# A change to a kernel

A Trainium2 kernel in raw Bass. Each change is traced through the code before it is run; then its result is given, and at the end why.

## The inputs

The reference program's inputs, by name, type and shape:

~~~text
L0_attn_x: float32 [8, 1024, 128]
L0_attn_w_qkv: float32 [128, 384]
L0_attn_w_out: float32 [128, 128]
L0_ffn_gate_w: float32 [128, 8]
L0_ffn_w1: float32 [8, 128, 512]
L0_ffn_b1: float32 [8, 512]
L0_ffn_w2: float32 [8, 512, 128]
L0_ffn_b2: float32 [8, 128]
L1_attn_norm1_scale: float32 [128]
L1_attn_norm2_scale: float32 [128]
L1_attn_w_qkv: float32 [128, 384]
L1_attn_w_out: float32 [128, 128]
L1_attn_w_gate: float32 [128, 128]
L1_attn_b_gate: float32 [128]
L1_attn_pos_bias: float32 [38, 16]
L1_attn_w_ffn_gate: float32 [128, 352]
L1_attn_w_ffn_up: float32 [128, 352]
L1_attn_w_ffn_down: float32 [352, 128]
L1_attn_offsets: int32 [38]
L1_ffn_routing_token: float32 [128]
L1_ffn_light_gamma: float32 [128]
L1_ffn_light_w1: float32 [128, 64]
L1_ffn_light_b1: float32 [64]
L1_ffn_light_w2: float32 [64, 128]
L1_ffn_light_b2: float32 [128]
L1_ffn_heavy_gamma: float32 [128]
L1_ffn_heavy_w1: float32 [128, 512]
L1_ffn_heavy_b1: float32 [512]
L1_ffn_heavy_w2: float32 [512, 128]
L1_ffn_heavy_b2: float32 [128]
~~~

## The kernel

This version passes the check below. Parts that the changes do not touch are left out, as marked.

~~~python
from contextlib import ExitStack
import math
import concourse.bass as bass
from concourse import mybir
F32 = mybir.dt.float32
BF16 = mybir.dt.bfloat16
I32 = mybir.dt.int32
ACT = mybir.ActivationFunctionType
ALU = mybir.AluOpType
AX = mybir.AxisListType
P = 128
B, S, D = 8, 1024, 128
T = B * S
H, HD = 16, 8
# ... lines 15 to 17 left out
GW = GT * P
NG = T // GW
HG = 4
NHG = H // HG
SPLIT_ROWS = 6 * HD
PAD_ROWS = 96
ALL_ROWS = PAD_ROWS + 3
# ... lines 25 to 27 left out
NE, FF = 8, 512
NOFF = 38
WINDOW = 256
WB = WINDOW // P + 1
# ... lines 32 to 35 left out
class Count:
    def __init__(self, sem, per, credits=0):
        self.sem, self.per, self.credits, self.base, self.c = sem, per, credits, 0, 0
    def start(self, n):
        self.base, self.c = (n + self.credits) * self.per, 0
# ... lines 41 to 43 left out
    def wait(self, eng):
        eng.wait_ge(self.sem, self.base + self.c)
    def wait_apart(self, eng, divider):
        wait_apart(eng, divider, (self.sem, self.base + self.c))
    def end(self):
# ... lines 49 to 57 left out
    def sb(self, name, shape, dt=F32):
        return self.ctx.enter_context(self.nc.sbuf_tensor(f"{self.name}_{name}", shape, dt))
# ... lines 60 to 63 left out
def wait_apart(eng, divider, *waits):
    for sem, value in waits:
        eng.wait_ge(sem, value)
    eng.sem_inc(divider, 1)
# ... lines 68 to 71 left out
def emit_identity(nc, eng, ident, sem):
    eng.memset(ident[:, :], 0.0).then_inc(sem, 1)
    eng.wait_ge(sem, 1)
    eng.affine_select(out=ident[:, :], in_=ident[:, :], compare_op=ALU.not_equal, fill=1.0, base=0,
# ... lines 76 to 105 left out
def qkv_phase(nc, sem, name, x_dram, w_qkv, q_scale, qd, kd, vd, norm_scale=None):
    rms = norm_scale is not None
    with Phase(nc, name) as ph:
# ... lines 109 to 120 left out
        parts = [[[ph.sb(f"part{s}{a}{j}", [P, GW], BF16) for j in range(3)] for a in range(2)] for s in range(2)]
# ... lines 122 to 126 left out
        setup, divider = sem("setup"), sem("divider")
# ... lines 128 to 149 left out
        def _(g):
# ... lines 151 to 154 left out
            with g.Fori(0, NG // 2) as i:
                for s in range(2):
# ... lines 157 to 160 left out
                    rc.end()
        @block.sync
        def _(sp):
# ... lines 164 to 170 left out
            def store(i, s):
                n = 2 * i + s
                sp.wait_ge(split_chain, (n + 1) * SPLIT_STEPS)
                for a, (dst, which) in enumerate(((qd, Q_PARTS), (kd, K_PARTS))):
                    for blk, part in enumerate(which):
                        sp.dma_start(dst[:, blk * HD:(blk + 1) * HD, bass.ds(n * GW, GW)],
                                     parts[s][a][part][:, :]).then_inc(parts_stored[s], 16)
# ... lines 178 to 189 left out
        def _(v):
# ... lines 191 to 196 left out
            def stats(i, s):
# ... lines 198 to 200 left out
                sc0.end()
            def norm(i, s):
# ... lines 203 to 212 left out
                ch.end()
            def split(i, s):
# ... lines 215 to 218 left out
                for a in range(2):
                    sc.inc(nc.vector.tensor_tensor(rest[s][a][:, :], ps_q[s][a][:, :], parts[s][a][0][:, :],
                                                   ALU.subtract))
                sc.wait(v)
                for a in range(2):
                    sc.inc(nc.vector.tensor_copy(parts[s][a][1][:, :], rest[s][a][:, :]))
                sc.wait(v)
                nc.vector.tensor_tensor(parts[s][0][2][:, :], rest[s][0][:, :], parts[s][0][1][:, :], ALU.subtract)
                sc.inc(nc.vector.tensor_tensor(parts[s][1][2][:, :], rest[s][1][:, :], parts[s][1][1][:, :],
                                               ALU.subtract))
                sc.end()
# ... lines 230 to 243 left out
        def _(a_):
# ... lines 245 to 247 left out
            with a_.Fori(0, NG // 2) as i:
                for s in range(2):
                    n = 2 * i + s
                    a_.wait_ge(t_done, n + 3)
                    a_.wait_ge(v_done, n + 1)
                    if rms:
                        nc.scalar.activation(xnT[s][:, :], ps_t[s][:, :], ACT.Copy, scale=nscale[:, 0:1])\
                            .then_inc(xnT_ready, 1)
                    else:
                        nc.scalar.activation(xnT[s][:, :], ps_t[s][:, :], ACT.Copy).then_inc(xnT_ready, 1)
                    a_.wait_ge(parts_stored[s], NSTORE * (i + 1))
                    for a in range(2):
                        a_.wait_ge(qk_done, 2 * n + a + 1)
                        nc.scalar.activation(parts[s][a][0][:, :], ps_q[s][a][:, :], ACT.Copy).then_inc(high_ready, 1)
                    a_.wait_ge(v_done, n + 3)
                    a_.wait_ge(v_stored[s], 16 * (i + 1))
                    nc.scalar.activation(v_out[s][:, :, :], ps_v[s][:, :].rearrange("p (t c) -> p t c", t=GT),
                                         ACT.Copy).then_inc(v_copied, 1)
                    a_.wait_ge(v_copied, n + 3)
                    a_.dma_start(rows_of(vd, n), v_out[s][:, :, :]).then_inc(v_stored[s], 16)
            for s in range(2):
                a_.wait_ge(v_stored[s], 16 * (NG // 2 + 1))
        @block.tensor
        def _(t_):
            t_.sem_inc(t_done, 2)
            t_.sem_inc(v_done, 2)
            for s in range(2):
                t_.sem_inc(v_stored[s], 16)
                t_.sem_inc(parts_stored[s], NSTORE)
            t_.wait_ge(setup, 2)
            t_.wait_ge(w_scaled, 1)
            def transposes(n, s):
                t_.wait_ge(norm_chain, (n + 3) * KN)
                t_.wait_ge(xnT_ready, n + 1)
                for t in range(GT):
                    last = nc.tensor.transpose(ps_t[s][:, t * P:(t + 1) * P], xr[s][:, t, :], ident[:, :])
                last.then_inc(t_done, 1)
            def products(n, s, i):
                t_.wait_ge(xnT_ready, n + 3)
                t_.wait_ge(parts_stored[s], NSTORE * (i + 1))
                for a in range(2):
                    nc.tensor.matmul(ps_q[s][a][:, :], w[:, a * D:(a + 1) * D], xnT[s][:, :], start=True, stop=True)\
                        .then_inc(qk_done, 1)
                t_.wait_ge(v_copied, n + 1)
                for t in range(GT):
                    last = nc.tensor.matmul(ps_v[s][:, t * D:(t + 1) * D], xnT[s][:, t * P:(t + 1) * P],
                                            w[:, 2 * D:3 * D], start=True, stop=True)
                last.then_inc(v_done, 1)
            transposes(0, 0)
            with t_.Fori(0, NG // 2 - 1) as i:
                transposes(2 * i + 1, 1)
                products(2 * i, 0, i)
                transposes(2 * i + 2, 0)
                products(2 * i + 1, 1, i)
            transposes(NG - 1, 1)
            products(NG - 2, 0, NG // 2 - 1)
            products(NG - 1, 1, NG // 2 - 1)
class Attention:
    def __init__(self, causal):
        self.causal = causal
        self.tiles = []
        for qb in range(TB):
            if not causal:
                k0 = max(0, qb - WB + 1)
                self.tiles += [(h, qb, k0 * P, (qb + 1 - k0) * P, True) for h in range(HG)]
            elif qb < 4:
                self.tiles += [(h, qb, 0, (qb + 1) * P, True) for h in range(HG)]
            else:
                self.tiles += [(h, qb, 0, 4 * P, False) for h in range(HG)]
                self.tiles += [(h, qb, 4 * P, (qb - 3) * P, True) for h in range(HG)]
        self.slots = []
        if causal:
            for half in range(2):
                for kb in range(4 * half + 4):
                    q0 = max(512 * half, P * kb)
                    for pair in range(2):
                        self.slots.append((kb, pair, q0, 512 * (half + 1) - q0))
        else:
            for kb in range(TB):
                q0 = kb * P
                for pair in range(2):
                    self.slots.append((kb, pair, q0, min(WB * P, S - q0)))
        self.masked = [k for k, (kb, _, q0, _) in enumerate(self.slots) if causal and q0 == kb * P]
        self.bank_end = [max(k for k, sl in enumerate(self.slots) if self.banks(sl)[b]) for b in range(2)]
# ... lines 332 to 340 stand in the diff
        done = 0
        for j, t in enumerate(self.tiles):
            at = first + room * done / total
            which, at = (self.late, at) if at < whole else (self.early, at - whole)
            which[max(k for k in range(self.n_slots) if starts[k] <= at)].append(j)
            done += t[3]
    @staticmethod
    def banks(slot):
        _, _, q0, n = slot
        out = []
        for b in range(2):
            lo, hi = max(q0, 512 * b), min(q0 + n, 512 * (b + 1))
# ... lines 353 to 362 stand in the diff
    NGR = B * NHG
    ML = 4
    with Phase(nc, name) as ph:
        Q = [ph.sb(f"Q{g}", [P, HG, S], BF16) for g in range(NHG)]
# ... lines 367 to 373 stand in the diff
        part_max = ph.sb("part_max", [P, HG])
        mx = ph.sb("mx", [P, HG, TB])
        mrest = ph.sb("mrest", [P, HG * TB])
        mparts = ph.sb("mparts", [P, 3, HG * TB], BF16)
        mT = ph.sb("mT", [3 * HG * TB, P], BF16)
        ident = ph.sb("ident", [P, P])
        identb = ph.sb("identb", [P, P], BF16)
        if causal:
            mask = ph.sb("mask", [P, 512])
        else:
            tab_k = ph.sb("tab_k", [P, H, WB * P])
            tab_q = ph.sb("tab_q", [P, H, WB * P])
            raw = [ph.sb(f"raw{s}", [P, H // 2, WB * P]) for s in range(2)]
            raw_loaded = [sem(f"raw_loaded{s}") for s in range(2)]
        ps1 = [ph.ps(f"ps1{s}") for s in range(2)]
        ps2 = [ph.ps(f"ps2{s}", [P, 2, 512]) for s in range(2)]
# ... lines 390 to 396 stand in the diff
        v_loaded = sem("v_loaded")
        v_spread = sem("v_spread")
        t1_done = sem("t1_done")
        t1_read = sem("t1_read")
        m_chain = sem("m_chain")
        m_sent = [sem(f"m_sent{g}") for g in range(NHG)]
        s2_done = sem("s2_done")
        s2_read = sem("s2_read")
        exp_done = sem("exp_done")
        masked = sem("masked")
        pv_done = sem("pv_done")
        o_copied = sem("o_copied")
        oT_done = sem("oT_done")
        o_chain = sem("o_chain")
# ... lines 411 to 421 stand in the diff
                        sp.wait_ge(tabs, i - 1)
                    sp.dma_start(raw[half][:, :, :], shifted_rows((bias_k, bias_q)[src], half * H // 2, H // 2))\
# ... lines 424 to 429 stand in the diff
                        .then_inc(qk_loaded[g], 16)
            def load_v(b):
                sp.wait_ge(v_spread, NHG * (b + 1))
                sp.dma_start(v_in[:, :, :], vd[bass.ds(b * S, S), :].rearrange("(t p) c -> p t c", p=P))\
                    .then_inc(v_loaded, 16)
            def store(b):
                sp.wait_ge(o_chain, 4 * (NHG * b + NHG) + 4)
                sp.dma_start(att_dram[bass.ds(b * S, S), :].rearrange("(t p) c -> p t c", p=P), att[:, :, :])\
                    .then_inc(att_stored, 16)
            def body(b, first=False, last=False):
                for g in range(NHG):
                    n = NHG * b + g
                    sp.wait_ge(t1_read, (n + 1) * TILES + 2)
                    for part in range(3):
                        sp.dma_start(Q[g][PAD_ROWS + part:PAD_ROWS + part + 1, :, :].rearrange("r h t -> r (h t)"),
                                     mT[part * HG * TB:(part + 1) * HG * TB, :]).then_inc(m_sent[g], 16)
                    if g == NHG - 1 and not last:
                        load_v(b + 1)
                    if not (last and g >= 1):
                        load(n + 3, b + (g + 3) // NHG, (g + 3) % NHG)
                    if g == 0 and not first:
                        store(b - 1)
            load(0, 0, 0)
            load_v(0)
            load(1, 0, 1)
            load(2, 0, 2)
            body(0, first=True)
            with sp.Fori(1, B - 1) as b:
                body(b)
            body(B - 1, last=True)
            store(B - 1)
            sp.wait_ge(att_stored, 16 * (B + 1))
        @block.gpsimd
        def _(g_):
            g_.sem_inc(v_spread, NHG)
            emit_identity(nc, g_, ident, setup)
            g_.memset(V[0][:, :, :, :], 0.0)
            g_.memset(V[1][:, :, :, :], 0.0).then_inc(setup, 1)
            g_.wait_ge(setup, 3)
            g_.memset(V[0][:, :, :, HD:HD + 1], 1.0)
            g_.memset(V[1][:, :, :, HD:HD + 1], 1.0).then_inc(setup, 1)
            if causal:
                g_.memset(mask[:, :], 0.0).then_inc(tabs, 1)
# ... lines 473 to 478 stand in the diff
                    n = NHG * b + g
                    wait_apart(g_, divider, (pv_done, NSL * (n + 3)))
                    nc.gpsimd.tensor_copy(V[g % 2][:, :, :, 0:HD],
                                          v_in[:, :, g * HG * HD:(g + 1) * HG * HD]
# ... lines 483 to 489 stand in the diff
        @block.scalar
        def _(a_):
            a_.sem_inc(exp_done, 2)
            if not causal:
                for i, (src, half) in enumerate(TABLE_PARTS):
                    a_.wait_ge(raw_loaded[half], 16 * (i // 2 + 1))
                    nc.scalar.activation((tab_k, tab_q)[src][:, half * H // 2:(half + 1) * H // 2, :],
                                         backwards(raw[half], H // 2), ACT.Copy).then_inc(tabs, 1)
            def copy_o(n, bank):
                a_.wait_ge(pv_done, NSL * (n + 4) + plan.bank_end[bank] + 1)
                a_.wait_ge(oT_done, 2 * n + bank + 1)
                nc.scalar.activation(O[bank][:, :], psO[bank][:, :], ACT.Copy).then_inc(o_copied, 1)
            def group(n, first=False):
                for k, (kb, pair, q0, w) in enumerate(plan.slots):
                    if causal:
# ... lines 505 to 517 stand in the diff
                for g in range(1, NHG + 1):
                    group(NHG * b + g)
            for g in range(1, NHG):
                group(NHG * (B - 1) + g)
            copy_o(NGR - 1, 1)
        @block.vector
        def _(v):
# ... lines 525 to 536 stand in the diff
            mc = Count(m_chain, ML)
            def tile(n, g, j):
                h, qb, k0, w, with_mask = plan.tiles[j]
                wait_apart(v, divider, (t1_done, n * TILES + j + 1))
                src = ps1[j % 2]
                if not with_mask:
                    nc.vector.tensor_reduce(part_max[:, h:h + 1], src[:, 0:w], AX.X, ALU.max).then_inc(t1_read, 1)
                    return
                start = part_max[:, h:h + 1] if causal and k0 else 3 * MASKED
                table = mask[:, 512 - w:512] if causal else tab_q[:, g * HG + h, WB * P - w:WB * P]
                nc.vector.tensor_tensor_reduce(out=src[:, 0:w], in0=src[:, 0:w], in1=table, scale=1.0, scalar=start,
                                               op0=ALU.add, op1=ALU.max, accum_out=mx[:, h, qb:qb + 1])\
                    .then_inc(t1_read, 1)
            def maxima(n):
                mc.start(n)
                v.wait_ge(t1_read, n * TILES + NTL + 2)
                m2 = mx[:, :, :].rearrange("p h t -> p (h t)")
                mc.inc(nc.vector.tensor_scalar(mparts[:, 0, :], m2, -1.0, None, ALU.mult))
                mc.wait(v)
                mc.inc(nc.vector.scalar_tensor_tensor(out=mrest[:, :], in0=m2, scalar=-1.0, in1=mparts[:, 0, :],
                                                      op0=ALU.mult, op1=ALU.subtract))
                mc.wait(v)
                mc.inc(nc.vector.tensor_copy(mparts[:, 1, :], mrest[:, :]))
                mc.wait(v)
                mc.inc(nc.vector.tensor_tensor(mparts[:, 2, :], mrest[:, :], mparts[:, 1, :], ALU.subtract))
                mc.end()
            def copy_maxima(n, b, g):
                v.wait_ge(t1_done, n * TILES + NTL + 2)
                if g > 0:
                    v.wait_ge(m_sent[g - 1], 48 * (b + 1))
                elif not (isinstance(b, int) and b == 0):
                    v.wait_ge(m_sent[NHG - 1], 48 * b)
                nc.vector.tensor_copy(mT[:, :], psT[0:3 * HG * TB, :]).then_inc(t1_read, 2)
# ... lines 570 to 578 stand in the diff
                if g == 0 and bank == 0:
                    v.wait_ge(att_stored, 16 * (b + 1))
                src = psO[bank][:, :].rearrange("p (t h e) -> p t h e", t=GT, h=HG)
                nc.vector.reciprocal(rec[bank][:, :, :, :], src[:, :, :, HD:HD + 1]).then_inc(o_chain, 1)
                v.wait_ge(o_chain, 4 * (n + 1) + 2 * bank + 1)
                nc.vector.tensor_tensor(att[:, GT * bank:GT * (bank + 1), g * HG * HD:(g + 1) * HG * HD]
                                        .rearrange("p t (h d) -> p t h d", d=HD),
                                        src[:, :, :, 0:HD], rec[bank][:, :, :, :].to_broadcast([P, GT, HG, HD]),
                                        ALU.mult).then_inc(o_chain, 1)
            def group(this, nxt, later, prev):
# ... lines 589 to 604 stand in the diff
                    tile(0, 0, j)
                maxima(0)
                copy_maxima(0, 0, 0)
                for j in range(sum(map(len, plan.late))):
                    tile(1, 1, j)
            walk(plan, B, group, before, after=lambda: norm(NGR - 1, B - 1, NHG - 1, 1), fori=v.Fori)
        @block.tensor
        def _(t_):
            t_.sem_inc(pv_done, 4 * NSL)
            t_.sem_inc(oT_done, 2)
            t_.wait_ge(setup, NSET)
            t_.wait_ge(identb_ready, 1)
            def tile(n, b, g, j):
                h, qb, k0, w, _ = plan.tiles[j]
                if j == 0:
                    t_.wait_ge(qk_loaded[g], 32 * (b + 1))
                t_.wait_ge(t1_read, n * TILES + j + 1)
                nc.tensor.matmul(ps1[j % 2][:, 0:w], Q[g][0:PAD_ROWS, h, qb * P:(qb + 1) * P],
                                 K[g][0:PAD_ROWS, h, k0:k0 + w], start=True, stop=True).then_inc(t1_done, 1)
            def turn_maxima(n):
                t_.wait_ge(m_chain, ML * (n + 1))
# ... lines 626 to 641 stand in the diff
                    t_.wait_ge(masked, n * NMASK + plan.masked.index(k) + 2)
                else:
                    t_.wait_ge(exp_done, n * NSL + k + 4)
                if k == 0:
                    t_.wait_ge(v_spread, n + NHG + 1)
                for bank in range(2):
                    if k == plan.bank_start[bank]:
                        t_.wait_ge(o_chain, 4 * n + 2 * (bank + 1))
                for bank, part in enumerate(plan.banks(plan.slots[k])):
                    if part is None:
                        continue
# ... lines 653 to 659 stand in the diff
            def turn_outputs(n, bank):
                t_.wait_ge(o_copied, 2 * n + bank + 1)
                for t in range(GT):
                    last = nc.tensor.transpose(psO[bank][:, t * P:(t + 1) * P], O[bank][:, t * P:(t + 1) * P],
                                               ident[:, :])
                last.then_inc(oT_done, 1)
# ... lines 666 to 685 stand in the diff
                turn_maxima(0)
# ... lines 687 to 693 stand in the diff
def walk(plan, n_seq, group, before, after, fori):
    def at(b, g):
        if g < 0:
            return (NHG * b + g, b - 1, NHG + g)
        return (NHG * b + g, b + g // NHG, g % NHG)
    def step(b, g, end=None, first=False):
        nxt, later = [at(b, g + i) if end is None or g + i < end else None for i in (1, 2)]
        group(at(b, g), nxt, later, None if first else at(b, g - 1))
    before()
    step(0, 0, first=True)
    with fori(0, n_seq - 1) as b:
        for g in range(1, NHG + 1):
            step(b, g)
    for g in range(1, NHG):
        step(n_seq - 1, g, end=NHG)
    after()
def skewed(fori, count, stages):
    most = max(lag for _, lag in stages)
    first = most + most % 2
    def step(half, r, fixed):
        for fn, lag in stages:
            s = (r - lag) % 2
            n = 2 * (half + (r - lag - s) // 2) + s
            if not fixed or 0 <= n < count:
                fn(n, s)
    for j in range(first):
        step(j // 2, j % 2, True)
    with fori(first // 2, count // 2) as i:
        for r in range(2):
            step(i, r, False)
    for j in range(count, count + most):
        step(j // 2, j % 2, True)
def uses(n, s):
    return (n - s) // 2 + 1 if isinstance(n, int) else (n + (2 - s)) // 2
def mix_phase(nc, sem, x_dram, att_dram, w_out, gate_w, x1_dram, xn_dram, onehot_all, weight_all):
    with Phase(nc, "mix") as ph:
        def two(name, shape, dt=F32):
            return [ph.sb(f"{name}{s}", shape, dt) for s in range(2)]
        x_in, a_in = two("x", [P, GT, D]), two("a", [P, GT, D])
        aT, x1, xn, xnT = two("aT", [P, GW]), two("x1", [P, GT, D]), two("xn", [P, GT, D]), two("xnT", [P, GW])
        st, mv, rstd = two("st", [P, GT, 6]), two("mv", [P, GT, 2]), two("rstd", [P, GT])
        top, diff, ex = two("top", [P, GT, 1]), two("diff", [P, GT, NE]), two("ex", [P, GT, NE])
        tot, pick, best = two("tot", [P, GT, 1]), two("pick", [P, GT, NE]), two("best", [P, GT, 1])
        wo, gw = ph.sb("wo", [P, D]), ph.sb("gw", [P, NE])
        ident, power = ph.sb("ident", [P, P]), ph.sb("power", [P, GT])
        order_i, order = ph.sb("order_i", [P, GT, NE], I32), ph.sb("order", [P, GT, NE])
        psA, psO, psT, psR = [[ph.ps(f"{k}{s}") for s in range(2)] for k in "AOTR"]
        setup, weights = sem("setup"), sem("weights")
        divider = sem("divider")
        in_loaded = [sem(f"in_loaded{s}") for s in range(2)]
        aT_done, aT_copied, out_done = sem("aT_done"), sem("aT_copied"), sem("out_done")
        norm_chain, rstd_chain, apply_done = sem("norm_chain"), sem("rstd_chain"), sem("apply_done")
        xT_done, xT_copied, logits_done = sem("xT_done"), sem("xT_copied"), sem("logits_done")
        diff_chain, ex_done, pick_chain = sem("diff_chain"), sem("ex_done"), sem("pick_chain")
        stored = [sem(f"stored{s}") for s in range(2)]
        NST = 1 + STATS_STEPS
        NPICK = 5
        block = ph.block()
        @block.sync
        def _(sp):
            for s in range(2):
                sp.sem_inc(stored[s], 32)
            sp.dma_start(wo[:, :], w_out).then_inc(weights, 16)
            sp.dma_start(gw[:, :], gate_w).then_inc(weights, 16)
            def load(n, s):
                sp.wait_ge(norm_chain, (n + 1) * NST)
                sp.wait_ge(aT_done, n + 1)
                sp.dma_start(x_in[s][:, :, :], rows_of(x_dram, n)).then_inc(in_loaded[s], 16)
                sp.dma_start(a_in[s][:, :, :], rows_of(att_dram, n)).then_inc(in_loaded[s], 16)
            def store(n, s):
                sp.wait_ge(apply_done, n + 3)
                sp.dma_start(rows_of(x1_dram, n), x1[s][:, :, :]).then_inc(stored[s], 16)
                sp.dma_start(rows_of(xn_dram, n), xn[s][:, :, :]).then_inc(stored[s], 16)
            skewed(sp.Fori, NG, [(store, 2), (load, 0)])
            for s in range(2):
                sp.wait_ge(stored[s], 32 * (NG // 2 + 1))
        @block.gpsimd
        def _(g):
            emit_identity(nc, g, ident, setup)
            g.memset(power[:, :], -0.5).then_inc(setup, 1)
# ... lines 774 to 777 left out
            def rstds(n, s):
# ... lines 779 to 781 left out
                rc.end()
# ... lines 783 to 799 left out
        def _(v):
# ... lines 801 to 807 left out
            def residual(n, s):
# ... lines 809 to 816 left out
                ch.end()
# ... lines 818 to 823 left out
            def logits(n, s):
# ... lines 825 to 832 left out
                dc.end()
            def choose(n, s):
# ... lines 835 to 845 left out
                pc.end()
# ... lines 847 to 878 left out
SORTED_TILES = (T + NE * (P - 1)) // P + 1
SORTED_TILES += SORTED_TILES % 2
def place_phase(nc, sem, onehot_all, place_all, expert_row):
    with Phase(nc, "place") as ph:
        before = ph.sb("before", [P, P])
# ... lines 884 to 890 left out
        tiles_i, tiles = ph.sb("tiles_i", [P, SORTED_TILES], I32), ph.sb("tiles", [P, SORTED_TILES])
        count = ph.sb("count", [P, NE, 1])
        over = ph.sb("over", [P, NE, NT])
        blocks, end = ph.sb("blocks", [P, NE]), ph.sb("end", [P, NE])
# ... lines 895 to 899 left out
        setup, ready, counted, chain = sem("setup"), sem("ready"), sem("counted"), sem("chain")
        block = ph.block()
        @block.gpsimd
        def _(g):
# ... lines 904 to 910 left out
            g.tensor_copy(tiles[:, :], tiles_i[:, :])
# ... lines 912 to 920 left out
        def _(v):
# ... lines 922 to 937 left out
            link(nc.vector.tensor_tensor_scan(end[:, :], blocks[:, :], zeros[:, 0:NE], 0.0, ALU.add, ALU.add))
            link(nc.vector.tensor_tensor(adj[:, :, 0], end[:, :], blocks[:, :], ALU.subtract))
# ... lines 940 to 947 left out
            link(nc.vector.tensor_tensor(past[:, :, :], tiles[:, :].unsqueeze(2).to_broadcast([P, SORTED_TILES, NE]),
                                         end[:, :].unsqueeze(1).to_broadcast([P, SORTED_TILES, NE]), ALU.is_ge))
# ... lines 950 to 956 left out
        setup, cleared = sem("setup"), sem("cleared")
# ... lines 958 to 984 left out
def experts_phase(nc, sem, sorted_dram, y_dram, w1, b1, w2, b2, expert_row):
    FC = FF // P
    with Phase(nc, "moe") as ph:
        def two(name, shape, dt=F32):
# ... lines 989 to 997 left out
        setup, weights = sem("setup"), sem("weights")
# ... lines 999 to 1004 left out
        def expert(eng, n):
            return eng.value_load(expert_row[0:1, bass.ds(n, 1)], min_val=0, max_val=NE - 1)
# ... lines 1007 to 1143 left out
def bias_phase(nc, sem, offsets, pos_bias, fwd_dram, rev_dram):
    NCH = WINDOW // P
    with Phase(nc, "bias") as ph:
# ... lines 1147 to 1156 left out
        setup, loaded, chain, shifted, exp_done, ln_done, turned, stored = [sem(k) for k in (
            "setup", "loaded", "chain", "shifted", "exp_done", "ln_done", "turned", "stored")]
# ... lines 1159 to 1180 left out
        def _(v):
# ... lines 1182 to 1189 left out
            for k in range(2 * NCH):
# ... lines 1191 to 1196 left out
                v.wait_ge(exp_done, k + 1)
# ... lines 1198 to 1204 left out
        def _(a_):
            for k in range(2 * NCH):
                a_.wait_ge(shifted, 2 * k + 1)
                nc.scalar.activation(val[:, :, :], val[:, :, :], ACT.Exp).then_inc(exp_done, 1)
# ... lines 1209 to 1219 left out
def backwards(t, n_heads):
    whole = t[:, :, :]
    return bass.AP(tensor=whole.tensor, offset=whole.offset + WB * P - 1,
                   ap=[list(whole.ap[0]), [WB * P, n_heads], [-1, WB * P]])
def gated_phase(nc, sem, x_dram, att_dram, w_gate, b_gate, norm1, w_out, sum_dram, xr_dram):
    with Phase(nc, "gate") as ph:
        def two(name, shape, dt=F32):
# ... lines 1227 to 1237 left out
        setup, weights = sem("setup"), sem("weights")
# ... lines 1239 to 1247 left out
        def _(sp):
            for s in range(2):
                sp.sem_inc(stored[s], 32)
            for dst, src in ((wg[:, :], w_gate), (wo[:, :], w_out), (bg[:, :], b_gate.rearrange("(c a) -> c a", a=1)),
                             (n1[:, :], norm1.rearrange("(c a) -> c a", a=1))):
                sp.dma_start(dst, src).then_inc(weights, 16)
# ... lines 1254 to 1266 left out
        def _(g):
# ... lines 1268 to 1272 left out
            def rstds(n, q):
# ... lines 1274 to 1277 left out
                rc.end()
# ... lines 1279 to 1286 left out
        def _(v):
# ... lines 1288 to 1294 left out
            def stats(n, q):
# ... lines 1296 to 1299 left out
                c1.end()
            def norm(n, q):
# ... lines 1302 to 1309 left out
                c2.end()
# ... lines 1311 to 1315 left out
            def residual(n, q):
# ... lines 1317 to 1330 left out
                c3.end()
# ... lines 1332 to 1337 left out
            def late(n, q):
                gating(n, q)
                residual(n, q)
            skewed4(v.Fori, NG, [(scale, 4), (late, 3), (norm, 2), (stats, 1)])
# ... lines 1342 to 1354 left out
        def _(t_):
# ... lines 1356 to 1359 left out
            def turn(n, q):
# ... lines 1361 to 1379 left out
            skewed4(t_.Fori, NG, [(rest, 3), (turn, 2)])
def skewed4(fori, count, stages):
    most = max(lag for _, lag in stages)
    first = -(-most // 4) * 4
# ... lines 1384 to 1389 left out
    for j in range(first):
        step(j // 4, j % 4, True)
    with fori(first // 4, count // 4) as i:
# ... lines 1393 to 1398 left out
def swiglu_phase(nc, sem, xr_dram, sum_dram, norm2, w_gate, w_up, w_down, x_dram):
    NC = len(F_CHUNKS)
    with Phase(nc, "swi") as ph:
        def two(name, shape, dt=F32):
# ... lines 1403 to 1412 left out
        setup, weights = sem("setup"), sem("weights")
# ... lines 1414 to 1419 left out
        def _(sp):
            for s in range(2):
                sp.sem_inc(stored[s], 16)
            for dst, src in ((wg[:, :], w_gate), (wu[:, :], w_up), (n2[:, :], norm2.rearrange("(c a) -> c a", a=1))):
                sp.dma_start(dst, src).then_inc(weights, 16)
            for c, (f0, fw) in enumerate(F_CHUNKS):
# ... lines 1426 to 1441 left out
        def _(a_):
# ... lines 1443 to 1449 left out
            def silu(n, q):
                for c, (f0, fw) in enumerate(F_CHUNKS):
# ... lines 1452 to 1457 left out
        def _(v):
            v.sem_inc(h_done, 2)
            v.sem_inc(x3_done, 4)
            def mult(n, q):
                v.wait_ge(down_done, n + 1)
                for c, (f0, fw) in enumerate(F_CHUNKS):
# ... lines 1464 to 1476 left out
        def _(t_):
# ... lines 1478 to 1482 left out
            def turn(n, q):
# ... lines 1484 to 1488 left out
            def up(n, q):
                t_.wait_ge(xT_copied, n + 3)
                for c, (f0, fw) in enumerate(F_CHUNKS):
# ... lines 1492 to 1496 left out
            def down(n, q):
                t_.wait_ge(h_done, NC * n + NC + 2)
                t_.wait_ge(x3_done, n + 3)
                for t in range(GT):
                    for c, (f0, fw) in enumerate(F_CHUNKS):
# ... lines 1502 to 1504 left out
            skewed4(t_.Fori, NG, [(down, 3), (up, 2), (turn, 1)])
LIGHT, HEAVY = D // 2, 4 * D
# ... lines 1507 to 1509 left out
def two_branch_phase(nc, sem, x_dram, token, light, heavy, base_dram, heavy_dram, s_all):
    HC = HEAVY // P
    with Phase(nc, "two") as ph:
        def two(name, shape, dt=F32):
# ... lines 1514 to 1516 left out
        hl, hh = two("hl", [LIGHT, GW]), two("hh", [P, HC, GW])
        base, hv, junk = two("base", [P, GT, D]), two("hv", [P, GT, D]), two("junk", [P, D])
# ... lines 1519 to 1529 left out
        setup, weights, scaled = sem("setup"), sem("weights"), sem("scaled")
# ... lines 1531 to 1540 left out
        one = lambda a: a.rearrange("(c a) -> c a", a=1)
# ... lines 1542 to 1548 left out
        def _(sp):
            for s in range(2):
                sp.sem_inc(stored[s], 32)
            for dst, src in loads:
                sp.dma_start(dst, src).then_inc(weights, 16)
# ... lines 1554 to 1565 left out
        def _(g):
# ... lines 1567 to 1570 left out
            def rstds(n, q):
# ... lines 1572 to 1575 left out
                rc.end()
            skewed8(g.Fori, NG, [(rstds, 1)])
        @block.vector
        def _(v):
# ... lines 1580 to 1586 left out
            def stats(n, q):
# ... lines 1588 to 1591 left out
                c1.end()
            def norm(n, q):
# ... lines 1594 to 1607 left out
                c2.end()
# ... lines 1609 to 1621 left out
        def _(a_):
            a_.sem_inc(gelu_done, 2 * UP)
            a_.wait_ge(weights, NW)
            def gelus(n, q):
                s = q % 2
                a_.wait_ge(down_done, n + 1)
                for c in range(UP):
# ... lines 1629 to 1631 left out
                    else:
                        ins = nc.scalar.activation(hh[s][:, c - 1, :], psH[c % 2][:, :], ACT.Gelu, bias=b1h[:, c - 1:c])
# ... lines 1634 to 1641 left out
        def _(t_):
# ... lines 1643 to 1646 left out
            def turn(n, q):
# ... lines 1648 to 1664 left out
            def down(n, q):
# ... lines 1666 to 1671 left out
                for t in range(GT):
                    for m in range(HC):
                        last = nc.tensor.matmul(psDH[s][:, t * D:(t + 1) * D], hh[s][:, m, t * P:(t + 1) * P],
                                                w2h[:, m, :], start=(m == 0), stop=(m == HC - 1))
                last.then_inc(down_done, 1)
            skewed8(t_.Fori, NG, [(down, 5), (up, 4), (turn, 3)])
# ... lines 1678 to 1709 left out
        spread, same, ident = ph.sb("spread", [B, B, 8]), ph.sb("same", [ROWS, B, 8]), ph.sb("ident", [P, P])
        psA, psB = ph.ps("psA"), ph.ps("psB")
        divider = sem("divider")
        setup, turned, chain, moved, zed, expd, lnd, dd = [sem(k) for k in (
            "setup", "turned", "chain", "moved", "zed", "expd", "lnd", "dd")]
# ... lines 1715 to 1808 left out
        base = [ph.sb(f"b{s}", [P, GT, D]) for s in range(2)]
# ... lines 1810 to 1844 left out
def program(nc, x, i, out):
    U32 = mybir.dt.uint32
    phase_name, used = [""], []
    def sem(name):
        used.append(nc.alloc_semaphore(name=f"{phase_name[0]}_{name}"))
        return used[-1]
# ... lines 1851 to 1854 left out
    if True:
# ... lines 1856 to 1858 left out
        vd, att = dram("values", [T, D]), dram("attention", [T, D])
# ... lines 1860 to 1922 left out
~~~

## The check

Each version is built for the chip and then run in the instruction-level simulator with its race detector on. The run must end, and the outputs must be finite and agree with the reference within bounds. A version can fail by a data race, a semaphore race, a deadlock, NaN or inf, wrong values, a read of memory that it has not written, or a refusal by the build. The simulator fills memory that was never written with NaN and refuses most reads of bytes that still belong to an earlier tile.

## Change 1, to the kernel above

~~~diff
--- before.py
+++ after.py
@@ -332,9 +332,10 @@
         self.bank_start = [min(k for k, sl in enumerate(self.slots) if self.banks(sl)[b]) for b in range(2)]
         self.n_tiles, self.n_slots = len(self.tiles), len(self.slots)
         assert self.n_tiles % 2 == 0 and self.n_slots % 4 == 0
-        self.last = self.n_slots - (10 if causal else 6)
+        self.last = self.n_slots - (10 if causal else 4)
+        self.turn = self.last + (3 if causal else 1)
         starts = [sum(sl[3] for sl in self.slots[:k]) for k in range(self.n_slots + 1)]
-        first, whole = starts[self.last + 2], starts[-1]
+        first, whole = starts[self.turn], starts[-1]
         room = whole - (first - starts[self.last + 1])
         total = sum(t[3] for t in self.tiles)
         self.late, self.early = [[[] for _ in self.slots] for _ in range(2)]
@@ -353,10 +354,9 @@
             out.append((lo, hi) if lo < hi else None)
         return out
 TABLE_PARTS = tuple((src, half) for src in range(2) for half in range(2))
-PV_LAG = 3
-P_BUFS = 4
 def attention_phase(nc, sem, name, qd, kd, vd, att_dram, causal, bias_k=None, bias_q=None):
     plan = Attention(causal)
+    pv_lag, p_bufs = (5, 8) if causal else (3, 4)
     NTL, NSL = plan.n_tiles, plan.n_slots
     TILES = NTL + 2
     NMASK = len(plan.masked)
@@ -367,7 +367,7 @@
         K = [ph.sb(f"K{g}", [P, HG, S], BF16) for g in range(NHG)]
         v_in = ph.sb("v", [P, TB, D])
         V = [ph.sb(f"V{s}", [P, TB, HG, 32]) for s in range(2)]
-        probs = [ph.sb(f"probs{s}", [P, 2, 512]) for s in range(P_BUFS)]
+        probs = [ph.sb(f"probs{s}", [P, 2, 512]) for s in range(p_bufs)]
         O = [ph.sb(f"O{b}", [P, 512]) for b in range(2)]
         att = ph.sb("att", [P, TB, D])
         rec = [ph.sb(f"rec{b}", [P, GT, HG, 1]) for b in range(2)]
@@ -390,7 +390,7 @@
         psO = [ph.ps(f"psO{b}") for b in range(2)]
         psT = ps1[0][:, 0:P // 2].bitcast(BF16)
         setup, divider = sem("setup"), sem("divider")
-        pads = sem("pads")
+        pads = [sem(f"pads{g}") for g in range(NHG)]
         identb_ready = sem("identb_ready")
         tabs = sem("tabs")
         qk_loaded = [sem(f"qk_loaded{g}") for g in range(NHG)]
@@ -411,11 +411,15 @@
         att_stored = sem("att_stored")
         NSET = 4
         block = ph.block()
+        def pad(eng, g):
+            fills = [(t[g][part, :, :], 0.0) for part in (slice(32, 64), slice(64, 96)) for t in (Q, K)]
+            for i, (dst, value) in enumerate(fills + [(K[g][PAD_ROWS:P, :, :], 1.0)]):
+                eng.memset(dst, value).then_inc(pads[g], 1)
+                eng.wait_ge(pads[g], i + 1)
         @block.sync
         def _(sp):
             sp.sem_inc(att_stored, 16)
             sp.wait_ge(setup, NSET)
-            sp.wait_ge(pads, 1)
             if not causal:
                 for i, (src, half) in enumerate(TABLE_PARTS):
                     if i >= 2:
@@ -424,6 +428,7 @@
                         .then_inc(raw_loaded[half], 16)
             def load(n, b, g):
                 sp.wait_ge(pv_done, NSL * (n + 1))
+                sp.wait_ge(pads[g], 5)
                 for dst, src in ((Q[g], qd), (K[g], kd)):
                     sp.dma_start(dst[0:SPLIT_ROWS, :, :],
                                  src[g * HG:(g + 1) * HG, :, bass.ds(b * S, S)].rearrange("h r t -> r h t"))\
@@ -473,6 +478,11 @@
                 g_.wait_ge(tabs, 1)
                 g_.affine_select(out=mask[:, 512 - P:512], in_=mask[:, 512 - P:512], compare_op=ALU.is_ge,
                                  fill=MASKED, base=0, pattern=[[-1, P]], channel_multiplier=1).then_inc(tabs, 1)
+            g_.wait_ge(setup, NSET)
+            if causal:
+                g_.wait_ge(tabs, 2)
+            for g in range(1, NHG):
+                pad(nc.gpsimd, g)
             with g_.Fori(0, B) as b:
                 g_.wait_ge(v_loaded, 16 * (b + 1))
                 for g in range(NHG):
@@ -483,7 +493,7 @@
                                           .rearrange("p t (h d) -> p t h d", d=HD)).then_inc(v_spread, 1)
                     for k in plan.masked:
                         wait_apart(g_, divider, (exp_done, n * NSL + k + 3))
-                        pt = probs[k % P_BUFS]
+                        pt = probs[k % p_bufs]
                         nc.gpsimd.affine_select(out=pt[:, :, 0:P], in_=pt[:, :, 0:P], compare_op=ALU.is_ge,
                                                 fill=0.0, base=0, pattern=[[0, 2], [1, P]],
                                                 channel_multiplier=-1).then_inc(masked, 1)
@@ -505,13 +515,13 @@
                         a_.wait_ge(s2_done, n * NSL + k + 1)
                     else:
                         a_.wait_ge(s2_read, n * NSL + k + 3)
-                    a_.wait_ge(pv_done, NSL * (n + 4) + k - P_BUFS + 1)
-                    pt = probs[k % P_BUFS]
+                    a_.wait_ge(pv_done, NSL * (n + 4) + k - p_bufs + 1)
+                    pt = probs[k % p_bufs]
                     src = ps2[k % 2] if causal else pt
                     nc.scalar.activation(pt[:, :, 0:w], src[:, :, 0:w], ACT.Exp).then_inc(exp_done, 1)
-                    if k == PV_LAG and not first:
+                    if k == pv_lag and not first:
                         copy_o(n - 1, 1)
-                    if k == plan.bank_end[0] + PV_LAG:
+                    if k == plan.bank_end[0] + pv_lag:
                         copy_o(n, 0)
             group(0, first=True)
             with a_.Fori(0, B - 1) as b:
@@ -525,12 +535,7 @@
             v.sem_inc(t1_read, 2)
             v.sem_inc(s2_read, 2)
             v.sem_inc(o_chain, 4)
-            for g in range(NHG):
-                for part in (slice(32, 64), slice(64, 96)):
-                    nc.vector.memset(Q[g][part, :, :], 0.0)
-                    nc.vector.memset(K[g][part, :, :], 0.0)
-                last = nc.vector.memset(K[g][PAD_ROWS:P, :, :], 1.0)
-            last.then_inc(pads, 1)
+            pad(nc.vector, 0)
             v.wait_ge(setup, NSET)
             nc.vector.tensor_copy(identb[:, :], ident[:, :]).then_inc(identb_ready, 1)
             v.wait_ge(tabs, 2 if causal else len(TABLE_PARTS))
@@ -570,9 +575,9 @@
             def add_bias(n, g, k):
                 kb, pair, q0, w = plan.slots[k]
                 v.wait_ge(s2_done, n * NSL + k + 1)
-                v.wait_ge(pv_done, NSL * (n + 4) + k - P_BUFS + 1)
+                v.wait_ge(pv_done, NSL * (n + 4) + k - p_bufs + 1)
                 h = g * HG + 2 * pair
-                nc.vector.tensor_tensor(probs[k % P_BUFS][:, :, 0:w], ps2[k % 2][:, :, 0:w], tab_k[:, h:h + 2, 0:w],
+                nc.vector.tensor_tensor(probs[k % p_bufs][:, :, 0:w], ps2[k % 2][:, :, 0:w], tab_k[:, h:h + 2, 0:w],
                                         ALU.add).then_inc(s2_read, 1)
             def norm(n, b, g, bank):
                 v.wait_ge(oT_done, 2 * n + bank + 3)
@@ -589,16 +594,16 @@
                 for k in range(NSL):
                     if not causal:
                         add_bias(this[0], this[2], k)
-                    if nxt and k == plan.last + 1:
+                    if nxt and k == plan.turn:
                         copy_maxima(*nxt)
                     for whose, tiles in ((nxt, plan.early[k]), (later, plan.late[k])):
                         for j in tiles if whose else ():
                             tile(whose[0], whose[2], j)
                     if nxt and k == plan.last:
                         maxima(nxt[0])
-                    if prev and k == PV_LAG + 2:
+                    if prev and k == pv_lag + 2:
                         norm(*prev, 1)
-                    if k == plan.bank_end[0] + PV_LAG + 3:
+                    if k == plan.bank_end[0] + pv_lag + 3:
                         norm(*this, 0)
             def before():
                 for j in range(NTL):
@@ -626,16 +631,17 @@
                 t_.wait_ge(t1_read, n * TILES + NTL + 1)
                 nc.tensor.transpose(psT[0:3 * HG * TB, :], mparts[:, :, :].rearrange("p a b -> p (a b)"),
                                     identb[:, :]).then_inc(t1_done, 2)
-            def slot(n, b, g, k):
+            def score(n, b, g, k, hh):
                 kb, pair, q0, w = plan.slots[k]
-                if k == 0:
+                if k == 0 and hh == 0:
                     t_.wait_ge(m_sent[g], 48 * (b + 1))
-                t_.wait_ge(exp_done if causal else s2_read, n * NSL + k + 1)
-                for hh in range(2):
-                    h = 2 * pair + hh
-                    last = nc.tensor.matmul(ps2[k % 2][:, hh, 0:w], K[g][0:ALL_ROWS, h, kb * P:(kb + 1) * P],
-                                            Q[g][0:ALL_ROWS, h, q0:q0 + w], start=True, stop=True)
-                last.then_inc(s2_done, 1)
+                if hh == 0:
+                    t_.wait_ge(exp_done if causal else s2_read, n * NSL + k + 1)
+                h = 2 * pair + hh
+                last = nc.tensor.matmul(ps2[k % 2][:, hh, 0:w], K[g][0:ALL_ROWS, h, kb * P:(kb + 1) * P],
+                                        Q[g][0:ALL_ROWS, h, q0:q0 + w], start=True, stop=True)
+                if hh == 1:
+                    last.then_inc(s2_done, 1)
             def values(n, g, k):
                 kb, _, q0, w = plan.slots[k]
                 if k in plan.masked:
@@ -653,7 +659,7 @@
                     for h in range(HG):
                         last = nc.tensor.matmul(psO[bank][32 * h:32 * h + 32, part[0] - 512 * bank:part[1] - 512 * bank],
                                                 V[g % 2][:, kb, h, :],
-                                                probs[(k + h // 2) % P_BUFS][:, h % 2, part[0] - q0:part[1] - q0],
+                                                probs[(k + h // 2) % p_bufs][:, h % 2, part[0] - q0:part[1] - q0],
                                                 start=(k == plan.bank_start[bank]),
                                                 stop=(k == plan.bank_end[bank] - 1), skip_group_check=True)
                 last.then_inc(pv_done, 2)
@@ -666,20 +672,30 @@
             def group(this, nxt, later, prev):
                 n, b, g = this
                 for k in range(NSL):
-                    slot(n, b, g, k)
-                    if k % 2 and k >= PV_LAG:
-                        values(n, g, k - PV_LAG)
-                    elif k % 2 and prev:
-                        values(prev[0], prev[2], NSL + k - PV_LAG)
-                    if prev and k == PV_LAG + 1:
+                    tiles = [(nxt, j) for j in plan.early[k]] if nxt else []
+                    tiles += [(later, j) for j in plan.late[k]] if later else []
+                    parts = 3 if k % 2 else 2
+                    if causal and nxt and k == plan.turn:
+                        turn_maxima(nxt[0])
+                    for i in range(parts):
+                        if i < 2:
+                            score(n, b, g, k, i)
+                        elif k >= pv_lag:
+                            values(n, g, k - pv_lag)
+                        elif prev:
+                            values(prev[0], prev[2], NSL + k - pv_lag)
+                        if not causal and nxt and k == plan.turn and i == 1:
+                            turn_maxima(nxt[0])
+                        if causal:
+                            first, end = i * len(tiles) // parts, (i + 1) * len(tiles) // parts
+                        else:
+                            first, end = (0, len(tiles)) if i == parts - 1 else (0, 0)
+                        for whose, j in tiles[first:end]:
+                            tile(*whose, j)
+                    if prev and k == pv_lag + 1:
                         turn_outputs(prev[0], 1)
-                    if k == plan.bank_end[0] + PV_LAG + 2:
+                    if k == plan.bank_end[0] + pv_lag + 2:
                         turn_outputs(n, 0)
-                    if nxt and k == plan.last + 1:
-                        turn_maxima(nxt[0])
-                    for whose, tiles in ((nxt, plan.early[k]), (later, plan.late[k])):
-                        for j in tiles if whose else ():
-                            tile(*whose, j)
             def before():
                 for j in range(NTL):
                     tile(0, 0, 0, j)
@@ -687,7 +703,7 @@
                 for j in range(sum(map(len, plan.late))):
                     tile(1, 0, 1, j)
             def finish():
-                for k in range(NSL + 1 - PV_LAG, NSL, 2):
+                for k in range(NSL + 1 - pv_lag, NSL, 2):
                     values(NGR - 1, NHG - 1, k)
                 turn_outputs(NGR - 1, 1)
             walk(plan, B, group, before, after=finish, fori=t_.Fori)
~~~

### Trace

1. Hunks in order.
- Plan: `last` for the non-causal plan goes from `n_slots - 6` to `- 4`. A new `turn` is `last + 3` (causal) or `last + 1`, and `first` is `starts[turn]`.
- `pv_lag, p_bufs` become (5, 8) causal and (3, 4) otherwise; `probs` follows.
- `pads` becomes four semaphores. `pad()` runs on vector for g=0 and on gpsimd for g=1..3, and `load` waits `pads[g]` for 5.
- Scalar, gpsimd and vector index `probs` modulo `p_bufs`. Copies and norms move with `pv_lag`, and `copy_maxima` moves to `turn`.
- Tensor: `slot` splits into `score(..., hh)`; tiles (`ps1`), `turn_maxima` (`psT` in `ps1[0]`) and values (`psO`) interleave differently. `finish` uses `pv_lag`.

2. Space. Causal probs grow from 16 to 32 KiB. Q and K take 64, v_in 4, V 8, O 4, att 4 and mask 2 KiB, with under 2 KiB of small tiles: about 120 KiB of roughly 208. PSUM is unchanged: ps1 2 banks, ps2 4, psO 2.

3. Pads. The fills are Q[32:64], K[32:64], Q[64:96], K[64:96], then K[96:128]=1.0, which makes five increments. Each is followed by `eng.wait_ge(pads[g], i + 1)`, and each semaphore has one incrementing engine. Could the loaded rows 32..47 be overwritten by a late memset? `sp.wait_ge(pads[g], 5)` precedes both DMAs. Tensor reads rows 0:96 after `qk_loaded[g]`, so it follows the pads through SP. K rows 96..98 are the fifth fill. Q rows 96..98 come from the mT DMAs, later in SP order, and `m_sent` is awaited at `k == 0 and hh == 0`. Every row is written before it is read.

4. Start-up cycle? Gpsimd waits `setup` 4: identity gives 2, V zeros give 3, V ones give 4, all from gpsimd itself. Causal `tabs` 2 is also its own. Vector pads g=0 before any wait on others. SP does load(0), load_v(0), then load(1), which needs gpsimd's pads; these precede gpsimd's wait on `v_loaded`. Non-causal table loads need only setup and scalar's `tabs`. There is no cycle. Memset starts 32, 64, 96 with 32 partitions are the regions filled before, and gpsimd may write SBUF by the Trainium skill's SBUF page.

5. Causal plan. Half 0 has widths 512,384,256,128 twice each (8 slots); half 1 has 512 ten times, then 384,256,128 twice each. NSL=24, `bank_end`=[7,23], `bank_start`=[0,8], masked = 0..7 and 16..23. last=14, turn=17. starts[15]=6144, starts[17]=7168, whole=9216, room=9216-1024=8192. Early positions stay below 7168+8192-9216=6144, so early slots are at most 14, and late slots are at least 17. Thus all tiles of nxt precede `maxima` at 14, and late tiles follow `turn_maxima` and `copy_maxima` at 17.

6. Non-causal plan. There are twelve slots of 384, two of 256, two of 128; NSL=16, last=12, turn=13, starts[13]=4864, whole=5376, room=5376. Early positions end below 4864, so at slot 12 or earlier. Late ones begin at 13. The order holds with no gap to spare.

7. Lag parity and wrap. Causal values at odd k use k-5: slot 5 gives 0, slot 23 gives 18, and the next group's slots 1 and 3 give 20 and 22. `finish` covers range(20,24,2), both pairs. Non-causal `finish` gives 14 alone. Slot counts 24 mod 8 and 16 mod 4 are 0, so `probs[k % p_bufs]` continues across groups.

8. Probs reuse. pv_done starts at 4*NSL and rises by 2. Exp k waits for `NSL*(n+4)+k-7`, a net count through slot k-8. For k=8 that is 1, met by values(0) at slot 5; for k=9 it is 2, the same pair. At n≥1, k=0, previous slot 16 must be done: pair 16 is issued at slot 21. At k=4, pair 20 is issued at slot 1; at k=6, pair 22 at slot 3. Each values waits `masked` index+2, or exp k+4 (initial 2), so both probs of the pair are complete and masked. No overwrite and no stall.

9. psO. Scalar copies (n-1,1) after exp 5, waiting for `NSL*(n+4)`; values(prev,22) was issued at slot 3. Turn follows at slot 6, norm at vector slot 7. Values(n,8), the first in bank 1, are at slot 13 and wait o_chain 4n+4, meaning norms through n-1. Bank 0: values(6) at slot 11, copy at 12, turn at 14, norm at 15; next bank 0 start is slot 5 of n+1 with 4(n+1)+2, which includes norm(n,0). Accumulation is never mixed with an unread bank. The O rewrite waits `oT_done` 2n+bank+1, through two turns back per bank.

10. Splitting score. Does exp see both halves when tiles sit between them? Only hh=1 increments `s2_done`. The Trainium skill's TensorE page says matmuls complete in program order, so hh=0 is covered. hh=0 waits exp n*NSL+k+1 (initial 2), so ps2[k%2] of slot k-2 was read; hh=1 follows it. Tiles touch only ps1.

11. Could a tile between scores block forever? Causal vector work depends on t1_done, oT_done, m_sent and att_stored. At slot 8 vector has passed norm(prev,1), which needs tensor slot 6. At 17 it has passed norm(n,0), which needs tensor slot 14, and maxima at 14. Tensor's tile order (early then late, ascending j) is vector's order; the cuts `i * len(tiles) // parts` cover every index once for 2 or 3 parts. `turn_maxima` waits m_chain, produced at vector 14, before the slot 15 norm. No cycle.

12. Non-causal slot 13. Tensor: score 13 (needs add_bias 11), turn_maxima, values(10), late tiles. Vector: add_bias 13 needs score 13 and pv count 10, met by values(8) at slot 11; then copy_maxima, tiles, norm(n,0), whose turn is tensor slot 12. turn_outputs now sits after slot 12's tiles, but vector reads those before any norm at 13. add_bias 14 needs values(10), issued in slot 13 and depending on exp 11. It runs.

13. ps1[0] around psT. turn_maxima waits all tiles read. Late tile 0 of group m waits t1_read m*TILES+1; with initial 2 this needs net m*TILES-1, reached only by copy_maxima's +2. Tile 1 uses ps1[1]. So psT is read before it is overwritten.

14. SP and gpsimd. store(b-1) waits norms through slot 7 of (b,0), ahead of norm(n,0) at 15, which waits att_stored 16(b+1). load(n+3) waits for groups through n-1, done by slot 3 of group n. The spread for group n waits groups through n-2; pair 22 of n-2 is issued at slot 3 of n-1, while gpsimd reaches the spread only after mask 23 of n-1. load_v(b+1) follows m_sent for g=3, so score 0 is not held.

15. Weighing. No fault survived. The riskiest new access is exp writing the eight-deep causal probs while values lag by five; `a_.wait_ge(pv_done, NSL * (n + 4) + k - p_bufs + 1)` closes it, with the needed values always issued earlier on tensor. The arithmetic is unchanged. The forecast is a pass.

Verdict before the run: it passes the check (chance of passing: 90 in 100).

### Result

The version passed the check.

## Why change 1 passed

A near version failed with a data race:

~~~text
RaceCondition: Serialization hazard (Pool instruction with Q7 core 2 writing SBUF partitions 32-47 then Pool instruction with Q7 core 0 writing SBUF partitions 32-47): the earlier instruction is Pool instruction #56 and engine Pool is only synchronized with Pool instructions through #55 when the current instruction issues; two Q7 cores both reading, or both writing, the same 16 SBUF partitions at the same time can corrupt data and hang the Pool engine (seen on trn2 hardware). Make the Pool engine wait for the earlier instruction's completion before it issues the current one.
Earlier instruction:
[cut]
~~~

From that version to this one:

~~~diff
--- before.py
+++ after.py
@@ -413,8 +413,8 @@
         block = ph.block()
         def pad(eng, g):
-            for part in (slice(32, 64), slice(64, 96)):
-                eng.memset(Q[g][part, :, :], 0.0)
-                eng.memset(K[g][part, :, :], 0.0)
-            eng.memset(K[g][PAD_ROWS:P, :, :], 1.0).then_inc(pads[g], 1)
+            fills = [(t[g][part, :, :], 0.0) for part in (slice(32, 64), slice(64, 96)) for t in (Q, K)]
+            for i, (dst, value) in enumerate(fills + [(K[g][PAD_ROWS:P, :, :], 1.0)]):
+                eng.memset(dst, value).then_inc(pads[g], 1)
+                eng.wait_ge(pads[g], i + 1)
         @block.sync
         def _(sp):
@@ -429,5 +429,5 @@
             def load(n, b, g):
                 sp.wait_ge(pv_done, NSL * (n + 1))
-                sp.wait_ge(pads[g], 1)
+                sp.wait_ge(pads[g], 5)
                 for dst, src in ((Q[g], qd), (K[g], kd)):
                     sp.dma_start(dst[0:SPLIT_ROWS, :, :],
@@ -479,4 +479,7 @@
                 g_.affine_select(out=mask[:, 512 - P:512], in_=mask[:, 512 - P:512], compare_op=ALU.is_ge,
                                  fill=MASKED, base=0, pattern=[[-1, P]], channel_multiplier=1).then_inc(tabs, 1)
+            g_.wait_ge(setup, NSET)
+            if causal:
+                g_.wait_ge(tabs, 2)
             for g in range(1, NHG):
                 pad(nc.gpsimd, g)
~~~

It holds because Pool's full-height work is finished before its padding begins. The rule comes from the message and the settled core numbering: Q7 cores are counted from the operand's start partition, and two of them may not write the same 16 partitions at once. In a 128-partition operand starting at 0, such as `V[1]` or `mask`, partitions 32-47 belong to core 2. In `eng.memset(dst, value)` on `Q[g][32:64]` they belong to core 0. The tiles differ, but the partitions coincide.

The near version ran `pad(nc.gpsimd, g)` directly after the last `affine_select` on `mask` (causal) or the `V` memsets, with no wait by Pool. Its message has core 2 then core 0 writing 32-47, with #56 not awaited. The earlier instruction is likely that causal `affine_select`; the cut message does not name it.

The added `g_.wait_ge(setup, NSET)` and, for causal, `g_.wait_ge(tabs, 2)` close this entry. At the exit, `eng.wait_ge(pads[g], i + 1)` completes every fill before the start-0 `tensor_copy` into `V`. Without it, core 0 on 96-111 could meet core 6 (not run). SP's wait of 5 matches the five increments. The kernel before the change padded on `nc.vector`, so Pool had no such pair.

On a chip. No chip run of this version is shown, and a pass in the simulator leaves that open.

The trace in hindsight. The forecast was right, but no step addressed the real risk. Steps 3 and 4 quote the deciding waits only for the rows' data and for a start-up cycle, and never compare Q7 cores between start 0 and start 32. Step 15 calls the `probs` reuse riskiest; that reuse does close.

Step 9 is false in "through two turns back per bank". `oT_done` 2n+bank+1, less the initial 2, covers turn (n-1, bank): one turn back on that bank, two back overall. The conclusion stands.

The plan figures 6144, 7168, 9216, 8192, 4864 and 5376 recount correctly. Step 4 takes identity's second `setup` increment from a left-out line. The pass settles, for the simulator, the doubts about deadlock and about the reordered `ps1`, `ps2` and `psO` accesses.

To carry over. When partial-height memsets move to Pool, number the Q7 cores from each operand's start partition and check that Pool itself waits for completion where start-0 work meets start-32, 64 or 96 work, both before and after the new block, even when the tiles differ.
